# Spare-row layout of the paired-chunk scatter: separate overflow rows per staging slot in pairs_dram, with the offset tables and region bases that go with it

A Trainium2 kernel in raw Bass, reviewed for correctness before it was run.

## The reference

~~~python
import numpy as np
import jax
import jax.numpy as jnp
def _softmax(x, axis=-1):
    return jax.nn.softmax(x, axis=axis)
def _gelu(x):
    return jax.nn.gelu(x, approximate=True)
def _silu(x):
    return jax.nn.silu(x)
def _sigmoid(x):
    return jax.nn.sigmoid(x)
def _layernorm(x, axis=-1, eps=1e-05):
    m = jnp.mean(x, axis=axis, keepdims=True)
    v = jnp.var(x, axis=axis, keepdims=True)
    return (x - m) / jnp.sqrt(v + eps)
def _scatter_add(tgt, idx, src, axis=0):
    return tgt.at[idx].add(src)
def _segment_sum(src, seg, n):
    return jax.ops.segment_sum(src, seg, n)
kernel_name = 'mk_gnn_preln_d1_gnn_r32_bc9a25'
def setup_inputs(seed: int=0):
    np.random.seed(seed)
    _w = jnp.asarray
    def _rec_inputs():
        import jax
        import jax.numpy as jnp
        _gk = jax.random.key(seed)
        x = -0.0005121 + 1.001 * jax.random.normal(jax.random.fold_in(_gk, 1), (3125, 64), jnp.float32)
        _s = jax.random.randint(jax.random.fold_in(_gk, 2), (25000,), 0, 3125, jnp.int32)
        _d = jax.random.randint(jax.random.fold_in(_gk, 3), (25000,), 0, 3125, jnp.int32)
        _loop = jnp.arange(3125, dtype=jnp.int32)
        src = jnp.concatenate([_s, _d, _loop])
        dst = jnp.concatenate([_d, _s, _loop])
        _o = jnp.argsort(dst, stable=True)
        src = src[_o]
        dst = dst[_o]
        edge_attr_64 = 0.000189758 + 1.00013 * jax.random.normal(jax.random.fold_in(_gk, 12), (53125, 64), jnp.float32)
        return (x, src, dst, edge_attr_64)
    x, src, dst, edge_attr_64 = _rec_inputs()
    def _L0_gnn_setup():
        import jax, jax.numpy as jnp
        import numpy as np
        N_NODES = 50000
        N_EDGES = 25000
        IN_NODE = 64
        IN_EDGE = 64
        HIDDEN = 128
        OUT_NODE = 64
        def _linear_params(key, fan_in, fan_out):
            k1, k2 = jax.random.split(key)
            bound = 1.0 / np.sqrt(fan_in)
            W = jax.random.uniform(k1, (fan_out, fan_in), jnp.float32, -bound, bound)
            b = jax.random.uniform(k2, (fan_out,), jnp.float32, -bound, bound)
            return (W, b)
        key = jax.random.key(seed)
        ks = jax.random.split(key, 10)
        src_node_features = jax.random.normal(ks[0], (N_NODES, IN_NODE), jnp.float32)
        edge_index = jax.random.randint(ks[1], (2, N_EDGES), 0, N_NODES, dtype=jnp.int32).astype(jnp.int64)
        edge_attr = jax.random.normal(ks[2], (N_EDGES, IN_EDGE), jnp.float32)
        u = jax.random.normal(ks[3], (1, 16), jnp.float32)
        batch = jnp.zeros((N_NODES,), jnp.int64)
        W1a, b1a = _linear_params(ks[4], IN_NODE + IN_EDGE, HIDDEN)
        W1b, b1b = _linear_params(ks[5], HIDDEN, OUT_NODE)
        W2a, b2a = _linear_params(ks[6], IN_NODE + OUT_NODE, HIDDEN)
        W2b, b2b = _linear_params(ks[7], HIDDEN, OUT_NODE)
        Wr, br = _linear_params(ks[8], OUT_NODE + IN_NODE, OUT_NODE)
        return {'src_node_features': src_node_features, 'edge_index': edge_index, 'edge_attr': edge_attr, 'u': u, 'batch': batch, 'W1a': W1a, 'b1a': b1a, 'W1b': W1b, 'b1b': b1b, 'W2a': W2a, 'b2a': b2a, 'W2b': W2b, 'b2b': b2b, 'Wr': Wr, 'br': br}
    _L0_gnn_all = _L0_gnn_setup()
    _L0_gnn_in = {k: v for k, v in _L0_gnn_all.items() if k in ('u', 'W1a', 'b1a', 'W1b', 'b1b', 'W2a', 'b2a', 'W2b', 'b2b', 'Wr', 'br')}
    del _L0_gnn_all
    return {'x': x, 'src': src, 'dst': dst, 'edge_attr_64': edge_attr_64, 'L0_gnn_u': _L0_gnn_in['u'], 'L0_gnn_W1a': _L0_gnn_in['W1a'], 'L0_gnn_b1a': _L0_gnn_in['b1a'], 'L0_gnn_W1b': _L0_gnn_in['W1b'], 'L0_gnn_b1b': _L0_gnn_in['b1b'], 'L0_gnn_W2a': _L0_gnn_in['W2a'], 'L0_gnn_b2a': _L0_gnn_in['b2a'], 'L0_gnn_W2b': _L0_gnn_in['W2b'], 'L0_gnn_b2b': _L0_gnn_in['b2b'], 'L0_gnn_Wr': _L0_gnn_in['Wr'], 'L0_gnn_br': _L0_gnn_in['br']}
def reference(x, src, dst, edge_attr_64, L0_gnn_u, L0_gnn_W1a, L0_gnn_b1a, L0_gnn_W1b, L0_gnn_b1b, L0_gnn_W2a, L0_gnn_b2a, L0_gnn_W2b, L0_gnn_b2b, L0_gnn_Wr, L0_gnn_br):
    import jax
    import jax.numpy as jnp
    def _L0_gnn_ref(src_node_features, edge_index, edge_attr, u, batch, W1a, b1a, W1b, b1b, W2a, b2a, W2b, b2b, Wr, br):
        import jax, jax.numpy as jnp
        import numpy as np
        N_NODES = 50000
        N_EDGES = 25000
        IN_NODE = 64
        IN_EDGE = 64
        HIDDEN = 128
        OUT_NODE = 64
        def _linear_params(key, fan_in, fan_out):
            k1, k2 = jax.random.split(key)
            bound = 1.0 / np.sqrt(fan_in)
            W = jax.random.uniform(k1, (fan_out, fan_in), jnp.float32, -bound, bound)
            b = jax.random.uniform(k2, (fan_out,), jnp.float32, -bound, bound)
            return (W, b)
        n_nodes = src_node_features.shape[0]
        row, col = (edge_index[0], edge_index[1])
        msg = jnp.concatenate([src_node_features[col], edge_attr], axis=1)
        h = jax.nn.relu(msg @ W1a.T + b1a)
        h = h @ W1b.T + b1b
        sums = jax.ops.segment_sum(h, row, num_segments=n_nodes)
        counts = jax.ops.segment_sum(jnp.ones((h.shape[0],), h.dtype), row, num_segments=n_nodes)
        agg = sums / jnp.maximum(counts, 1.0)[:, None]
        z = jnp.concatenate([src_node_features, agg], axis=1)
        z = jax.nn.relu(z @ W2a.T + b2a)
        z = z @ W2b.T + b2b
        out = jnp.concatenate([z, src_node_features], axis=1) @ Wr.T + br
        return out
    edge_index = jnp.stack([src, dst])
    batch0 = jnp.zeros((3125,), jnp.int32)
    h = jnp.maximum(_layernorm(x, axis=-1), 0.0)
    x = x + _L0_gnn_ref(h, edge_index, edge_attr_64, L0_gnn_u, batch0, L0_gnn_W1a, L0_gnn_b1a, L0_gnn_W1b, L0_gnn_b1b, L0_gnn_W2a, L0_gnn_b2a, L0_gnn_W2b, L0_gnn_b2b, L0_gnn_Wr, L0_gnn_br)
    return x
_drawn_inputs = setup_inputs
def setup_inputs(seed=0):
    import zlib
    import numpy as np
    out = dict(_drawn_inputs(seed))
    spreads = {}
    factors = {'edge_attr_64': 8.0,
     'L0_gnn_W1a': 8.0,
     'L0_gnn_b1a': 31.231,
     'L0_gnn_W1b': 8.0,
     'L0_gnn_b1b': 60.644,
     'L0_gnn_b2a': 28.118,
     'L0_gnn_b2b': 11.325,
     'L0_gnn_br': 4.42}
    for name, (base, spread) in spreads.items():
        noise = np.random.default_rng([zlib.crc32(name.encode()), seed]).standard_normal(out[name].shape)
        drawn = base * np.exp(spread * noise) if base else spread * noise
        out[name] = jnp.asarray(drawn.astype(out[name].dtype))
    for name, factor in factors.items():
        out[name] = (out[name] * factor).astype(out[name].dtype)
    return out
~~~

## The kernel before

This version failed with a data race:

~~~text
RaceCondition: Single-core race (core 0)
WRITE(pairs_dram) without proper synchronization with prior op WRITE(pairs_dram) that updates chunk_rows_scattered_0 to 16, but this WRITE only waited on chunk_rows_scattered_0 >= 0. Both are SDMA packets (numbered per (queue, engine) ring, over the whole run, in the order their producers registered them): prior is packet #64 on SWDGE queue 0 (qPoolDynamic) engine 14; current is packet #68 on SWDGE queue 0 (qPoolDynamic) engine 14: same ring (engine 14), but no packet from #64 up to (not including) #68 carries DMB or WB, and a bit on the later packet itself orders nothing before it. Remedy: DM [cut]
Prior Instruction I-759 :  PL DMACopy out=[dt.float32@pairs_dram_set:[[288, 28800], [1, 288]]] in=[dt.float32@pay2_set:[[3456, 128], [1, 288]], dt.int32@pos_c_set:[[12, 128], [1, 1]], R[Pool_last_index_757]] queue=qPoolDynamic mode=Copy oob_is_err=True cce_op=AluOpType.bypass single_packet=False ant_dge_precooked=False  update:S[chunk_rows_scattered_0]+=16
Current Instruction I-772 :  PL DMACopy out=[dt.float32@pairs_dram_set:[[288, 28800], [1, 288]]] in=[dt.float32@pay2_set+1152:[[3456, 128], [1, 288]], dt.int32@pos_c_set+4:[[12, 128], [1, 1]], R[Pool_last_index_770]] queue=qPoolDynamic mode=Copy oob_is_err=True cce_op=AluOpType.bypass single_packet=False ant_dge_precooked=False  update:S[chunk_rows_scattered_1]+=16
~~~

Parts that the change does not touch are left out, as marked.

~~~python
import math
from contextlib import ExitStack
import concourse.bass as bass
from concourse import mybir
ORDER = "OOOO" + "CCO" * 4 + "CO" * 4 + "OOOO"
TILE_A, TILE_B = 116, 115
LEADS = dict(O=17, C=21)
def lane_edges(E):
    lanes, e = [], 0
    for kind in ORDER:
        for fill in (128,) * 16 if kind == "O" else (TILE_A, TILE_B) * 8:
            lanes += [e + p if p < fill and e + p < E else -1 for p in range(128)]
            e += fill
    assert e >= E
    return lanes
def gnn_layer(nc, x_chunks, x, src_cols, dst, dst_blocks, dst_cols, edges_T, edges_rows, w_early, w_late, out):
    f32, i32, bf16, f32r = mybir.dt.float32, mybir.dt.int32, mybir.dt.bfloat16, mybir.dt.float32r
    ALU, ACT, AX = mybir.AluOpType, mybir.ActivationFunctionType, mybir.AxisListType
    N, D = x.shape
    HID = 128
    EP = edges_T.shape[1]
    GE, BE, K = 1024, 512, 8
    NG, NBK, NP = EP // GE, EP // BE, EP // GE // 2
    E_REAL = 53125
    NB, BN = 25, 125
    NQ, PK = NB + 1, 2 * K
    WS, HB = 64, 512
    KW = GE // HB
    PER_NODE = 17
    assert N * PER_NODE == E_REAL and NP == len(ORDER)
    UNIT, UNITS = TILE_A + TILE_B, K // 2
    assert (UNIT + NB) // 2 <= 128
    O_PAIRS = [i for i in range(NP) if ORDER[i] == "O"]
    C_PAIRS = [i for i in range(NP) if ORDER[i] == "C"]
    C_GROUPS = [2 * i + v for i in C_PAIRS for v in (0, 1)]
    BLOCK = [HB if kind == "O" else 2 * UNIT for kind in ORDER]
    LEAD = [LEADS[kind] for kind in ORDER]
    EDGE0 = [2 * KW * sum(BLOCK[:i]) for i in range(NP + 1)]
    RUNS = [i for i in range(NP) if i == 0 or ORDER[i] != ORDER[i - 1]] + [NP]
    KT = [K] * NG
    for v in (0, 1):
        KT[NG - 2 + v] = min(K, max(0, -(-(E_REAL - EDGE0[NP - 1] - v * GE) // 128)))
    LG = NG if KT[NG - 1] else NG - 1
    O_GROUPS = [g for g in range(LG) if ORDER[g // 2] == "O"]
    assert O_PAIRS[-1] == NP - 1 and KT[NG - 2] > 0
    PARTS = [UNITS if g in C_GROUPS else -(-KT[g] * 2 // K) for g in range(LG)]
    PART0 = [sum(PARTS[:g]) for g in range(LG + 1)]
    def window(i, c):
        return round((EDGE0[i] + c * BLOCK[i]) / PER_NODE) - LEAD[i]
    PAD_L, PAD_R = 32, 112
    SEEN = WS - 2
# ... lines 52 to 54 left out
    MAGIC = 1.5 * 2 ** 23
    EPS = 1e-5
    PAIRS = [5, 5, 2, 2, 2]
    PAIRED = [5, 5, 2]
    NPH, NCP = len(PAIRS), len(PAIRED)
    STARTS = [sum(PAIRS[:ph]) for ph in range(NPH + 1)]
    assert STARTS[-1] == len(O_PAIRS)
    FIRST_GROUP = [2 * O_PAIRS[STARTS[ph]] for ph in range(NPH)] + [NG]
    C_STARTS = [sum(PAIRED[:p]) for p in range(NCP + 1)]
    assert C_STARTS[-1] == len(C_PAIRS)
    FIRST_PAIRED = [2 * C_PAIRS[C_STARTS[p]] for p in range(NCP)]
    END_GROUP = [2 * O_PAIRS[STARTS[ph + 1] - 1] + 2 for ph in range(NPH)] + [2 * C_PAIRS[C_STARTS[p + 1] - 1] + 2 for p in range(NCP)]
    def expected(ph):
        edges = sum(min(E_REAL, EDGE0[i + 1]) - EDGE0[i] for i in O_PAIRS[STARTS[ph]:STARTS[ph + 1]])
        return edges / NB
    C = [math.ceil((expected(ph) + 3.8 * math.sqrt(expected(ph))) / 128) for ph in range(NPH)]
    ROOM = [min(C[ph] * 128, 32 * math.ceil((C[ph] * 128 - expected(ph) + 4.5 * math.sqrt(expected(ph))) / 32)) for ph in range(NPH)]
    LEAST = [C[ph] * 128 - ROOM[ph] for ph in range(NPH)]
    assert all(0 < ROOM[ph] <= min(256, C[ph] * 128) for ph in range(NPH))
    BEGIN = [sum(C[:ph]) * NB * 128 for ph in range(NPH)]
    SLOTS = sum(C) * NB * 128
    SPILL = 2 * GE * max(PAIRS)
    RW, SW = HID + 16, HID + 2
    MARK, ONE, DEST = HID, HID + 1, HID + 2
    HW = DEST + 1
    CR = 3
    CU = UNITS * len(C_GROUPS)
    c_mean = [2 * UNITS * pairs * (UNIT / NB / 2 + 0.25) for pairs in PAIRED]
    c_dev = [math.sqrt(2 * UNITS * pairs * (UNIT / NB / 4 + 0.0625)) for pairs in PAIRED]
    CT = [math.ceil((c_mean[p] + 3.8 * c_dev[p]) / 128) for p in range(NCP)]
    C_CAP = [tiles * 128 for tiles in CT]
    C_BEGIN = [UNITS * 128 + NB * sum(C_CAP[:p]) for p in range(NCP)]
    C_ROOM = [min(C_CAP[p], 32 * math.ceil((C_CAP[p] - c_mean[p] + 4.5 * c_dev[p]) / 32)) for p in range(NCP)]
    C_LEAST = [C_CAP[p] - C_ROOM[p] for p in range(NCP)]
    assert all(0 < room <= 256 for room in C_ROOM)
    C_SLOTS = C_BEGIN[-1] + NB * C_CAP[-1] + CU * 128
    assert C_SLOTS < 2 ** 15
    XR, PR = 2, 2
    MIDDLE = 127.5
    SCALE = 256
    TB = C + [2 * tiles for tiles in CT]
    X_PARTS = [(0, 2), (2, 9), (9, NB)]
    HALVES = [(0, 112), (112, BN)]
    CLEAR_PIECES = [(0, 7), (7, 13), (13, 19), (19, NB)]
    PAIRS_BEFORE_CLEAR = 2
    CLEAR_FROM = 6
    ACT_FROM = 6
    EB, DB, WB, PB = 3, 4, 2, 4
    TPR = 12
    BUSY = 20
    RR = 4
    Z_BUCKETS, H_BUCKETS = 4, 4
    AFTER_PHASE = [4, 4, 2, 2, 0, 4, 3, 2]
    sum_rounds = []
    for ph in sorted(range(NPH + NCP), key=lambda ph: END_GROUP[ph] + AFTER_PHASE[ph]):
        m = min(512 // SW, TPR // TB[ph])
        for b0 in range(0, NB, m):
            sum_rounds.append(("sum", ph, b0, min(m, NB - b0)))
    tail_rounds = [v for v in sum_rounds if v[1] == NPH - 1]
    node_rounds = [("check", 0, 0, 0)]
    node_rounds += [("h", 0, b, min(H_BUCKETS, NB - b)) for b in range(0, NB, H_BUCKETS)]
    node_rounds += [("z", 0, b, min(Z_BUCKETS, NB - b)) for b in range(0, NB, Z_BUCKETS)]
    def matmuls(v):
        kind, ph, b0, m = v
        return m * TB[ph] if kind == "sum" else 5
    ROUNDS_FROM, FULL_FROM, EARLY_SHARE, MOST = 7, 10, 10, 32
    SHARES = dict(OO=25, CO=12, OC=14, CC=2)
    FIRST_BAD = 2 + 2 * (NPH + NCP)
# ... lines 123 to 125 left out
    def ready(v, g):
        kind, ph = v[:2]
        return kind != "sum" or g >= END_GROUP[ph] + AFTER_PHASE[ph]
    room = 0
    for g in range(LG):
# ... lines 131 to 151 left out
    NT0 = len(rounds) - len(tail_rounds)
    sum_no = {r: n for n, r in enumerate(r for r, v in enumerate(rounds) if v[0] == "sum")}
    perm_no = {r: n for n, r in enumerate(r for r, v in enumerate(rounds) if v[0] == "perm")}
    taken_by = [sum(v[0] != "perm" for v in rounds[:r + 1]) for r in range(len(rounds))]
    copied_by = [sum(v[0] == "perm" for v in rounds[:r + 1]) for r in range(len(rounds))]
    round_of = {n: r for r, n in sum_no.items()}
    first_round = [min(r for r, v in enumerate(rounds) if v[0] == "sum" and v[1] == ph) for ph in range(NPH + NCP)]
    perm_rounds = [[rounds.index(("perm", c, half, 0)) for half in range(2)] for c in range(len(C_GROUPS))]
    last_perm = [halves[1] for halves in perm_rounds]
    def last_touch(r):
        kind, ph, b0, m = rounds[r]
        return max([q for q in range(r) if rounds[q][0] == "sum" and rounds[q][2] < b0 + m and b0 < rounds[q][2] + rounds[q][3]],
                   default=None)
    with ExitStack() as ctx:
        def sb(name, shape, dt=f32):
            return ctx.enter_context(nc.sbuf_tensor(name, shape, dt))
        def sem(name):
            return ctx.enter_context(nc.semaphore(name))
# ... lines 170 to 221 left out
        region_fill = sb("region_fill", [1, NQ])
        dstb = sb("dstb", [128, DB // 2, GE], i32)
        eo = sb("eo", [128, EB, GE])
        pw = sb("pw", [128, WB, KW, HID])
        pay = sb("pay", [128, PB, K, RW])
        rows = sb("rows", [128, RR, TPR, RW])
        oh2 = sb("oh2", [128, 2, TPR, BN])
        flat_oh2 = oh2[:].rearrange("p r t i -> p (r t i)")
        beside = flat_oh2[0:1, 0:4 * NP * KW].rearrange("p (m v e) -> p m v e", m=2, v=2)
        slot_no = flat_oh2[:, 0:256]
        staged = xs[0:TILE_A].rearrange("p b f -> p (b f)")[:, 0:XR * K * D].rearrange("p (r k f) -> p r k f", r=XR, f=D)
        x_hi = sb("x_hi", [TILE_A, XR, K, 128], f32r)
        x_lo = sb("x_lo", [TILE_A, XR, K, 128], f32r)
        perm = sb("perm", [TILE_A, PR, 4, 256], f32r)
        moved = sb("moved", [128, 2, 512])
        pwx = sb("pwx", [128, 2, KW, HW])
        near_c = sb("near_c", [128, NP, KW])
        place_one = sb("place_one", [128, 1])
        dst_x = sb("dst_x", [128, 2, PK])
        pay2 = sb("pay2", [128, CR, UNITS, 2 * RW])
        pos_c = sb("pos_c", [128, CR, UNITS], i32)
        spare = sb("spare", [128, UNITS])
        unit_first = sb("unit_first", [128, PK])
        src_b = sb("src_b", [128, PK], bf16)
        bucket_bt = sb("bucket_bt", [128, NB, PK], bf16)
        eq_c = sb("eq_c", [128, NB, PK], bf16)
        picked = slot_t[:].rearrange("p k b -> p (k b)")[:, 0:NB * PK].rearrange("p (b k) -> p b k", b=NB)
        wx = sb("wx", [128, 2, PK])
        slot_x = sb("slot_x", [128, 2, PK])
        dest_x = sb("dest_x", [128, 2, PK])
        unit_row = sb("unit_row", [128, K + 1, 2])
        unit_p = sb("unit_p", [128, 2])
        bucket_p = sb("bucket_p", [128, 1])
        steps = sb("steps", [UNITS * NB, 2, NB, PK + 1], bf16)
        rows_m = sb("rows_m", [UNITS * NB, 2])
        rows_b = sb("rows_b", [UNITS * NB, 2, 128], bf16)
        c_first = sb("c_first", [33, NCP, NB])
        sums = sb("sums", [BN, NB, SW])
        flat_eo = eo[:].rearrange("p u e -> p (u e)")[0:BN]
        tot = flat_eo[:, 0:6 * SW].rearrange("p (q v w) -> p q v w", q=2, v=3)
        cnt = sb("cnt", [BN, 2, 3, 4])
        sbar = flat_eo[:, 1024:1024 + 6 * HID].rearrange("p (q v w) -> p q v w", q=2, v=3)
        flat_pay2 = pay2[:].rearrange("p r u w -> p (r u w)")
        sbarT, zt, z1T = (flat_pay2[:, k * 6 * BN:(k + 1) * 6 * BN].rearrange("p (q n) -> p q n", q=2) for k in range(3))
        ot = xs
        slots_dram = nc.dram_tensor("slots_dram", (SLOTS + SPILL + 2 * GE, RW), f32, kind="Internal").ap()
        pairs_dram = nc.dram_tensor("pairs_dram", (C_SLOTS, 2 * RW), f32, kind="Internal").ap()
        proj_dram = nc.dram_tensor("proj_dram", (N, HID), f32, kind="Internal").ap()
        flat_rows = rows[:].rearrange("p r t w -> p (r t w)")
        NS = NB * (PK + 1)
        steps_a, steps_b = (flat_rows[0:UNITS * NB, k * NS:(k + 1) * NS].rearrange("p (b t) -> p b t", b=NB) for k in range(2))
        node_row = flat_rows[:, 0:NB * BN]
        s_row = flat_rows[:, NB * BN:NB * BN + SW]
# ... lines 275 to 282 left out
        bank = ctx.enter_context(nc.psum_tensor("bank", [128, 8, 512], f32))
        RANK_ALL = bank[:, 6, 0:(PK + 1) * NQ].rearrange("p (k b) -> p k b", b=NQ)
        RANK = RANK_ALL[:, 0:PK, :]
        marks_near, marks_all, buckets_near, slots_near = bank[:, 3, 0:BN], bank[:, 3, 0:128], bank[:, 3, 128:128 + NQ], bank[:, 3, 256:512]
        HIDDEN_BANKS, Z_BANKS = 3, (2, 6)
# ... lines 288 to 301 left out
        S = {k: sem(v) for k, v in names.items()}
# ... lines 303 to 312 left out
        s_sc = [sem(f"rows_scattered_{u}") for u in range(PB)]
        s_cfill = [sem(f"chunk_regions_cleared_{p}") for p in range(NCP)]
        s_sc2 = [sem(f"chunk_rows_scattered_{u}") for u in range(CR)]
        s_rows = [sem(f"regions_loaded_{u}") for u in range(RR)]
        L = {k: sem("slow_" + k) for k in ("ea", "pg", "H", "r", "hot", "use", "acc", "sums", "stage", "iota", "gate", "p", "pe", "pj",
# ... lines 318 to 320 left out
        def region(ph, b, m):
            if ph >= NPH:
                p = ph - NPH
                first = C_BEGIN[p] + b * C_CAP[p]
                return pairs_dram[first:first + m * C_CAP[p], :].rearrange("(v p t) w -> p v (t w)", p=128, t=CT[p])
            first = BEGIN[ph] + b * C[ph] * 128
            return slots_dram[first:first + m * C[ph] * 128, :].rearrange("(v p t) w -> p v (t w)", p=128, t=C[ph])
# ... lines 328 to 341 left out
        ONES_EARLY = X_PARTS[0][1] * BN
# ... lines 343 to 354 left out
        NJ = len(tails)
        OUT_AT = [3, 6, NJ - 2, NJ]
        OUT_PARTS = [HALVES, HALVES, [(0, BN)], [(0, BN)]]
        block = ctx.enter_context(nc.Block())
        @block.sync
        def _(sp):
# ... lines 361 to 438 left out
            for g in range(3, LG):
# ... lines 440 to 445 left out
                for ph in range(1, NPH):
                    piece = len(CLEAR_PIECES) - (FIRST_GROUP[ph] - g) // 2
                    if g % 2 == 0 and 0 <= piece < len(CLEAR_PIECES):
                        clear(ph, piece)
                for p in range(1, NCP):
                    piece = len(CLEAR_PIECES) - (FIRST_PAIRED[p] - g) // 2
                    if g % 2 == 0 and 0 <= piece < len(CLEAR_PIECES):
# ... lines 453 to 475 left out
            for upto, parts in zip(OUT_AT, OUT_PARTS):
# ... lines 477 to 480 left out
                lo = hi
            sp.wait_ge(S["out"], 16 * sum(len(parts) for parts in OUT_PARTS))
            sp.wait_ge(S["flag"], 1)
            is_bad = sp.value_load(flag[0:1, 0:1], min_val=0, max_val=1)
# ... lines 485 to 493 left out
        def _(pool):
            G = nc.gpsimd
            def count(t, pattern, first, down):
                return G.iota(t, pattern=pattern, base=first, channel_multiplier=down, allow_small_or_imprecise_dtypes=True)
            G.memset(ident[:], 0.0).then_inc(S["id"], 1)
            count(place[:], [[0, 1]], 0, 1).then_inc(S["ones"], 1)
            def lanes_from(n):
                i0, i1 = RUNS[n], RUNS[n + 1]
                return count(lane[:, i0:i1, :], [[2 * KW * BLOCK[i0], i1 - i0], [BLOCK[i0], KW]], EDGE0[i0] - PER_NODE * LEAD[i0], 0)
            lanes_from(0).then_inc(S["lane"], 1)
            pool.wait_ge(S["id"], 1)
            G.affine_select(out=ident[:], in_=ident[:], compare_op=ALU.not_equal, fill=1.0, base=0,
                            pattern=[[-1, 128]], channel_multiplier=1).then_inc(S["id"], 1)
            pool.wait_ge(S["id"], 2)
            G.memset(ones_row[:], 1.0).then_inc(S["ones"], 1)
            G.memset(hT[D:D + 1, 0:ONES_EARLY], 1.0).then_inc(S["ones"], 1)
            pool.wait_ge(S["ones"], 3)
            count(bucket_row[:], [[1, NQ]], 0, 0).then_inc(S["const"], 1)
            G.memset(all_rows[:], 1.0).then_inc(S["const"], 1)
            G.memset(below[:], 1.0)
            for ph in range(NPH):
                count(base[:, ph, 0:NB], [[C[ph] * 128, NB]], BEGIN[ph], 0)
            G.memset(base[:, :, NB:NQ], float(SLOTS + SPILL)).then_inc(S["id"], 1)
            pool.wait_ge(S["id"], 3)
            G.affine_select(out=below[:], in_=below[:], compare_op=ALU.is_gt, fill=0.0, base=0,
                            pattern=[[1, 128]], channel_multiplier=-1).then_inc(S["const"], 1)
            for n in range(1, len(RUNS) - 1):
                last = lanes_from(n)
            last.then_inc(S["lane"], 1)
            count(marks[:], [[1, 128]], 1, 0).then_inc(S["const"], 1)
            count(slot_no.rearrange("p (h s) -> p h s", h=2), [[1, 2], [2, 128]], 0, 0)
            count(spare[:], [[128, UNITS]], 0, 1)
            count(unit_first[:], [[0, 2], [128, UNITS], [0, 2]], 0, 0)
            count(unit_row[:], [[1, K + 1], [0, 2]], 0, 0)
            for p in range(NCP):
                last = count(c_first[:, p, :], [[C_CAP[p], NB]], C_BEGIN[p], 0)
            last.then_inc(S["late"], 1)
            pool.wait_ge(S["pad"], 1)
            for g in range(LG):
                if g in C_GROUPS:
                    c = C_GROUPS.index(g)
                    u = c % CR
                    if c % 2 == 0 and c // 2 in C_STARTS:
                        pool.wait_ge(s_cfill[C_STARTS.index(c // 2)], 16 * len(CLEAR_PIECES))
                    pool.wait_ge(S["ev"], made(g))
                    for k in range(UNITS):
                        pool.indirect_dma_start(out=pairs_dram[:, :], out_offset=bass.IndirectOffsetOnAxis(ap=pos_c[:, u, k:k + 1], axis=0),
                                                in_=pay2[:, u, k, :], in_offset=None, bounds_check=None).then_inc(s_sc2[u], 16)
                    continue
                n = O_GROUPS.index(g)
                u = n % PB
                if n == 2 * PAIRS_BEFORE_CLEAR:
                    pool.wait_ge(s_fill[0], 16 * len(CLEAR_PIECES))
                if n and n % 2 == 0 and n // 2 in STARTS:
# ... lines 548 to 568 left out
        def _(dve):
            V = nc.vector
# ... lines 571 to 575 left out
            def center(part):
                b0, b1 = X_PARTS[part]
                dve.wait_ge(s_x[part], 16 * len(HALVES))
                link(V.tensor_reduce(stat[:, 0, b0:b1], xs[:, b0:b1, :], axis=AX.X, op=ALU.add))
                link(V.tensor_scalar(stat[:, 0, b0:b1], stat[:, 0, b0:b1], 1.0 / D, None, ALU.mult))
                V.tensor_tensor(xc[:, b0:b1, :], xs[:, b0:b1, :], stat[:, 0, b0:b1].unsqueeze(2).to_broadcast((BN, b1 - b0, D)),
                                ALU.subtract).then_inc(S["xc"], 1)
            def variance(part):
                b0, b1 = X_PARTS[part]
                dve.wait_ge(S["sq"], part + 1)
                link(V.tensor_reduce(stat[:, 1, b0:b1], ot[:, b0:b1, :], axis=AX.X, op=ALU.add))
                V.tensor_scalar(stat[:, 1, b0:b1], stat[:, 1, b0:b1], 1.0 / D, EPS, ALU.mult, ALU.add).then_inc(S["var"], 1)
            def make_h(part):
                b0, b1 = X_PARTS[part]
# ... lines 590 to 592 left out
                V.tensor_tensor(h[:, b0:b1, :], xc[:, b0:b1, :], stat[:, 3, b0:b1].unsqueeze(2).to_broadcast((BN, b1 - b0, D)),
                                ALU.mult).then_inc(S["h"], 1)
            V.memset(zeros[:, 0:2 * RW], 0.0).then_inc(S["zero"], 1)
            V.memset(hT_all[:, 0:PAD_L], 0.0)
# ... lines 597 to 602 left out
            variance(0)
            link(V.tensor_scalar(lane[:, 0:RUNS[1], :], lane[:, 0:RUNS[1], :], 1.0 / PER_NODE, MAGIC, ALU.mult, ALU.add))
            link(V.tensor_scalar(lane[:, 0:RUNS[1], :], lane[:, 0:RUNS[1], :], -MAGIC, place[:], ALU.add, ALU.add))
            dve.wait_ge(s_src, 16)
# ... lines 607 to 645 left out
            def split_row(parts, row, unit, ready):
                link(V.tensor_scalar(parts[:], row, MAGIC * unit, -MAGIC * unit, ALU.add, ALU.add))
                V.tensor_tensor(parts[32:33, :], row[32:33, :], parts[32:33, :], ALU.subtract).then_inc(ready, 1)
            def late_lanes():
                dve.wait_ge(S["lane"], 2)
# ... lines 651 to 653 left out
                link(V.tensor_scalar(place_one[:], place[:], 1.0, None, ALU.add))
                V.tensor_scalar(near_c[:], lane[:], place_one[:], None, ALU.subtract)
                V.tensor_scalar(minus_lane[:], lane[:], -1.0, None, ALU.mult).then_inc(S["ml"], 1)
            def chunk_marks():
                dve.wait_ge(S["late"], 1)
                V.memset(pay2[:].rearrange("p r u (h w) -> p (r u h) w", w=RW)[:, :, SW:RW], 0.0)
                V.tensor_copy(bucket_bt[:], bucket_row[:, 0:NB].unsqueeze(2).to_broadcast((128, NB, PK)))
                link(V.tensor_scalar(c_first[:], c_first[:], float(SCALE), None, ALU.mult))
                split_row(c_parts, c_first[:, 0, :], 2 * SCALE * SCALE, S["cw"])
                V.tensor_scalar(slots_near, slot_no, -MIDDLE, None, ALU.add)
                V.memset(x_lo[:].bitcast(f32), 0.0)
                link(V.memset(pwx[:], 0.0))
                for s in range(2):
                    V.tensor_scalar(pwx[:, s, :, MARK], place[:].to_broadcast((128, KW)), float(WS * s + SEEN), None, ALU.is_equal)
                    V.tensor_scalar(pwx[:, s, :, DEST], place[:].to_broadcast((128, KW)), float(WS * s + SEEN + 1), None, ALU.is_equal)
                V.tensor_scalar(pwx[:, 0, :, ONE], place[:].to_broadcast((128, KW)), SEEN - 0.5, None, ALU.is_lt)
                link(V.tensor_scalar(pwx[:, 1, :, ONE], place[:].to_broadcast((128, KW)), WS - 0.5, None, ALU.is_gt))
                V.scalar_tensor_tensor(pwx[:, 1, :, ONE], place[:].to_broadcast((128, KW)), WS + SEEN - 0.5, pwx[:, 1, :, ONE], ALU.is_lt, ALU.mult
                                       ).then_inc(S["xw"], 1)
                link(V.tensor_scalar(bucket_p[:], place[:], 1.0 / UNITS, 0.5 / UNITS - 0.5, ALU.mult, ALU.add))
                link(V.tensor_scalar(bucket_p[:], bucket_p[:], MAGIC, -MAGIC, ALU.add, ALU.add))
                link(V.scalar_tensor_tensor(unit_p[:, 0:1], bucket_p[:], -float(UNITS), place[:], ALU.mult, ALU.add))
                link(V.tensor_scalar(unit_p[:, 0:1], unit_p[:, 0:1], 2.0, None, ALU.mult))
                link(V.tensor_scalar(unit_p[:, 1:2], unit_p[:, 0:1], 1.0, None, ALU.add))
            def chunk_steps(q):
                UB = UNITS * NB
                units = unit_row[0:UB].rearrange("p u s -> p (u s)")[:, 0:PK + 1].unsqueeze(1).to_broadcast((UB, NB, PK + 1))
                buckets = bucket_row[0:UB, 0:NB].unsqueeze(2).to_broadcast((UB, NB, PK + 1))
                link(V.tensor_scalar(steps_a, units, unit_p[0:UB, q:q + 1], 2.0 - SCALE, ALU.is_equal, ALU.mult))
                V.tensor_scalar(steps_b, buckets, bucket_p[0:UB, :], float(SCALE), ALU.is_equal, ALU.mult)
                link(V.scalar_tensor_tensor(steps_a, buckets, bucket_p[0:UB, :], steps_a, ALU.is_gt, ALU.mult))
                link(V.scalar_tensor_tensor(steps_b, units, unit_p[0:UB, q:q + 1], steps_b, ALU.is_gt, ALU.mult))
                link(V.tensor_tensor(steps[:, q], steps_a, steps_b, ALU.add))
            def chunk_rows(r):
# ... lines 688 to 691 left out
                V.tensor_tensor(dst_x[:, n % 2, :].rearrange("p (v c t) -> p v c t", v=2, c=KW),
                                dst_all[:, 2 * K * i:2 * K * i + PK].rearrange("p (v c t) -> p v c t", v=2, c=KW),
                                near_c[:, i, :].unsqueeze(1).unsqueeze(3).to_broadcast((128, 2, KW, K // KW)), ALU.subtract)
                link(V.tensor_copy(src_b[:], srcq[:, 2 * i:2 * i + 2, :].rearrange("p g k -> p (g k)")))
                V.tensor_tensor(eq_c[:], src_b[:].unsqueeze(1).to_broadcast((128, NB, PK)), bucket_bt[:], ALU.is_equal).then_inc(S["eqc"], 1)
            def features(c):
# ... lines 698 to 700 left out
                dve.wait_ge(S["xhi"], c + 1)
                dest = dest_x[0:TILE_A, pair, lanes]
                link(V.tensor_copy(hi[:, :, e + SEEN + 1], dest))
                V.tensor_tensor(lo[:, :, e + SEEN + 1], dest, hi[:, :, e + SEEN + 1].bitcast(f32), ALU.subtract)
                V.tensor_tensor(hi[:, :, e:e + SEEN], marks_all[0:TILE_A, e:e + SEEN].unsqueeze(1).to_broadcast((TILE_A, K, SEEN)),
                                dst_x[0:TILE_A, pair, lanes].unsqueeze(2).to_broadcast((TILE_A, K, SEEN)), ALU.is_equal)
                V.tensor_tensor(lo[:, :, edges_in(c)], staged[:, c % XR], hi[:, :, edges_in(c)].bitcast(f32), ALU.subtract).then_inc(S["xp"], 1)
            def unit_onehots(r):
                kind, c, half, _ = rounds[r]
                n = perm_no[r]
                if half == 0:
                    features(c)
                if n >= PR:
                    dve.wait_ge(S["ag"], unit_round[n - PR] + 1)
                k = K * (c % 2) + 4 * half
                V.tensor_tensor(perm[:, n % PR], slots_near[0:TILE_A].unsqueeze(1).to_broadcast((TILE_A, 4, 256)),
                                slot_x[0:TILE_A, c // 2 % 2, k:k + 4].unsqueeze(2).to_broadcast((TILE_A, 4, 256)), ALU.is_equal).then_inc(S["ohp"], 1)
            def take_row_counts(r):
                dve.wait_ge(S["ag"], r + 1)
                V.tensor_scalar(rows_m[:], bank[0:UNITS * NB, 4 + r % 2, 0:2], 0.5 + 2.0 ** -10, MAGIC, ALU.mult, ALU.add).then_inc(S["tk"], 1)
                dve.wait_ge(S["tk"], taken_by[r])
                V.tensor_scalar(rows_b[:], rows_m[:].unsqueeze(2).to_broadcast((UNITS * NB, 2, 128)), -MAGIC, None, ALU.add).then_inc(S["rb"], 1)
            def take_chunk_ranks(r):
                kind, n, _, _ = rounds[r]
                W = bank[:, 4 + r % 2, 0:NB * (PK + 1)].rearrange("p (b t) -> p b t", t=PK + 1)
                dve.wait_ge(S["ag"], r + 1)
                link(V.tensor_copy(c_carry[:], W[0:33, :, PK]))
                V.scalar_tensor_tensor(picked[:], W[:, :, 0:PK], -MIDDLE, eq_c[:], ALU.add, ALU.mult).then_inc(S["tk"], 1)
                dve.wait_ge(S["tk"], taken_by[r])
                link(V.tensor_reduce(wx[:, 0, :], picked[:].rearrange("p b t -> p t b"), axis=AX.X, op=ALU.add))
                link(V.tensor_scalar(wx[:, 1, :], wx[:, 0, :], MAGIC * SCALE, -MAGIC * SCALE, ALU.add, ALU.add))
                link(V.tensor_tensor(slot_x[:, n % 2, :], wx[:, 0, :], wx[:, 1, :], ALU.subtract))
                V.scalar_tensor_tensor(dest_x[:, n % 2, :], wx[:, 1, :], 1.0 / SCALE, unit_first[:], ALU.mult, ALU.subtract)
                if n + 1 not in C_STARTS:
                    split_row(c_parts, c_carry[:], 2 * SCALE * SCALE, S["cw"])
                    return
                p = C_STARTS.index(n + 1) - 1
                check_chunks(p)
                if p + 1 < NCP:
                    split_row(c_parts, c_first[:, p + 1, :], 2 * SCALE * SCALE, S["cw"])
            def onehot(n):
                dve.wait_ge(s_dst[n % DB], 16 * (n // DB + 1))
                if n >= EB:
                    dve.wait_ge(S["H"], made(O_GROUPS[n - EB]))
                for a in range(KW):
                    p = node_half(n)
                    V.tensor_scalar(eo[p, n % EB, a * HB:(a + 1) * HB], dstb[p, n % DB // 2, a * HB:(a + 1) * HB],
                                    lane[p, O_GROUPS[n] // 2, a:a + 1], None, ALU.is_equal).then_inc(S["oh"], 1)
            def hots(r):
                kind, ph, b0, m = rounds[r]
                if kind == "ccount":
                    chunk_rows(r)
                if kind == "perm":
                    unit_onehots(r)
                if kind != "sum":
                    return
                if r >= 2:
# ... lines 758 to 766 left out
            def take(r):
# ... lines 768 to 777 left out
                dve.wait_ge(S["ag"], r + 1)
                if kind == "sum":
                    if last_touch(r) is None:
                        dve.wait_ge(S["sz"], 1)
# ... lines 782 to 790 left out
                else:
                    seen = bank[0:1, 4 + r % 2, 0:2 * NBK].rearrange("p (m i v c) -> p m v i c", m=2, v=2, c=KW)
                    near = lane[0:1, :, :]
                    for v in range(2):
                        V.tensor_tensor(beside[:, 0, v, :].rearrange("p (i c) -> p i c", c=KW), seen[:, 0, v], near, ALU.subtract)
                        last = V.tensor_tensor(beside[:, 1, v, :].rearrange("p (i c) -> p i c", c=KW), near, seen[:, 1, v], ALU.subtract)
                    last.then_inc(S["tk"], 1)
                    dve.wait_ge(S["tk"], taken_by[r])
# ... lines 799 to 930 left out
            with dve.If(is_bad > 0):
# ... lines 932 to 953 left out
                for b in range(NB):
# ... lines 955 to 958 left out
                    step(V.tensor_scalar(cnt[:, 0, 0, 3:4], sums[:, b, MARK:ONE], 0.5, None, ALU.is_lt))
                    V.tensor_scalar(sbar[:, 0, 0, :], sums[:, b, 0:HID], cnt[:, 0, 0, 2:3], None, ALU.mult).then_inc(L["mean"], 1)
                    dve.wait_ge(L["meanT"], b + 1)
                    V.tensor_copy(s_miss[:, 0:BN], bank[0:1, 1, 0:BN])
# ... lines 963 to 968 left out
        def _(act):
            A = nc.scalar
# ... lines 971 to 1003 left out
            def relu(g):
# ... lines 1005 to 1008 left out
                for half in range(PARTS[g]):
                    part = PART0[g] + half
                    k0, k1 = half * K // 2, min(KT[g], (half + 1) * K // 2)
                    act.wait_ge(S["H"], part + 1)
                    A.activation(pay[:, u, k0:k1, 0:HID], bank[:, part % HIDDEN_BANKS, 0:(k1 - k0) * HID].rearrange("p (k h) -> p k h", h=HID),
                                 ACT.Relu).then_inc(S["ev"], 1)
            def onehot(n):
# ... lines 1016 to 1022 left out
                for half in range(PARTS[g]):
                    for a in range(half * KW // 2, (half + 1) * KW // 2):
                        last = A.activation(eo[p, n % EB, a * HB:(a + 1) * HB], dstb[p, n % DB // 2, a * HB:(a + 1) * HB], ACT.Square,
                                            bias=minus_lane[p, g // 2, a:a + 1])
                    last.then_inc(S["sqo"], 1)
                    act.wait_ge(S["sqo"], 2 * (n - ACT_FROM) + half + 1)
                    e = eo[p, n % EB, half * GE // 2:(half + 1) * GE // 2]
                    A.activation(e, e, ACT.Relu, scale=-1.0, bias=one[p, :]).then_inc(S["oha"], 1)
            def round_features(c):
                act.wait_ge(s_xe[c % XR], 16 * (c // XR + 1))
                if c >= XR:
                    act.wait_ge(S["ag"], last_perm[c - XR] + 1)
                A.copy(x_hi[:, c % XR, :, ones_in(c) + SEEN], mark[0:TILE_A, C_GROUPS[c], :])
                A.copy(x_hi[:, c % XR, :, edges_in(c)], staged[:, c % XR]).then_inc(S["xhi"], 1)
            def copy_moved(r):
                n = perm_no[r]
                if n >= 2:
                    kind, c, half, _ = rounds[unit_round[n - 2]]
                    act.wait_ge(S["H"], PART0[C_GROUPS[c]] + 2 * half + 2)
                act.wait_ge(S["ag"], r + 1)
                A.copy(moved[:, n % 2, :], bank[:, 4 + r % 2, :]).then_inc(S["ep"], 1)
            def relu_unit(c, u):
                part = PART0[C_GROUPS[c]] + u
                if u == 0 and c >= CR:
                    act.wait_ge(s_sc2[c % CR], chunk_scatters_of(c % CR, c))
                act.wait_ge(S["H"], part + 1)
                A.activation(pay2[:, c % CR, u, :].rearrange("p (h w) -> p h w", w=RW)[:, :, 0:SW],
                             bank[:, part % HIDDEN_BANKS, 0:2 * HW].rearrange("p (h w) -> p h w", w=HW)[:, :, 0:SW], ACT.Relu)
                A.activation(pos_c[:, c % CR, u:u + 1], bank[:, part % HIDDEN_BANKS, DEST:DEST + 1], ACT.Identity, bias=spare[:, u:u + 1]
                             ).then_inc(S["ev"], 1)
            def late_weights():
                act.wait_ge(S["wm"], 1)
                A.copy(wc[:], bank[:, 4, 0:HID])
                A.copy(w2r[:], bank[:, 4, 128:128 + D])
                A.activation(z_bias[:], bank[:, 4, 192:193], ACT.Identity, bias=b2a)
                A.activation(v_row[:], bank[0:1, 4, 320:320 + HID], ACT.Identity, scale=-1.0)
                A.copy(wl[D:D + 1, 576:576 + D], bank[D:D + 1, 4, 256:256 + D]).then_inc(S["we"], 1)
                act.wait_ge(S["we"], 1)
            squares(0)
            deviation(0)
            evacuate_hT(0)
            copy_window(0)
            copy_window(1)
            relu(0)
            relu(1)
            squares(1)
            deviation(1)
            evacuate_hT(1)
            copy_window(2)
            copy_window(3)
# ... lines 1073 to 1078 left out
            for g in range(3, LG):
                if g in C_GROUPS:
# ... lines 1081 to 1085 left out
                    for r in perm_rounds[c]:
                        copy_moved(r)
                    for u in range(UNITS):
                        relu_unit(c, u)
                else:
# ... lines 1091 to 1146 left out
        def _(pe):
            T = nc.tensor
            I = ident
# ... lines 1150 to 1174 left out
            def ranks_from(j):
# ... lines 1176 to 1180 left out
                else:
                    pe.wait_ge(S["rkd"], j - sum(b <= j for b in STARTS[1:]))
                    T.matmul(RANK_ALL, two_rows[:], row_parts[:].unsqueeze(1).to_broadcast((33, PK + 1, NQ)), start=True, stop=True, skip_group_check=True)
            pe.wait_ge(S["ones"], 3)
# ... lines 1185 to 1201 left out
            def hidden(g):
# ... lines 1203 to 1208 left out
                for k in range(KT[g]):
                    a, part = k * KW // K, PART0[g] + k * 2 // K
                    if k % (K // 2) == 0 and part >= HIDDEN_BANKS:
                        pe.wait_ge(S["ev"], part - HIDDEN_BANKS + 1)
                    if k % (K // KW) == 0:
                        if n < ACT_FROM:
# ... lines 1215 to 1221 left out
            def paired_hidden(c, half):
# ... lines 1223 to 1229 left out
                for u in (2 * half, 2 * half + 1):
                    part = PART0[g] + u
                    pe.wait_ge(S["ev"], part - HIDDEN_BANKS + 1)
                    for side in range(2):
                        first = 256 * (u % 2) + 128 * side
# ... lines 1235 to 1237 left out
            def sum_round(r):
# ... lines 1239 to 1271 left out
                elif kind == "crank":
                    pe.wait_ge(S["rb"], ph + 1)
                    pe.wait_ge(S["cw"], ph + 1)
                    W = o[:, 0:NB * (PK + 1)].rearrange("p (b t) -> p b t", t=PK + 1)
# ... lines 1276 to 1406 left out
def kernel(**inputs):
# ... lines 1408 to 1413 left out
    N, D = x.shape
    E = src.shape[0]
    lanes = np.array(lane_edges(E))
    real = lanes >= 0
    EP = lanes.size
# ... lines 1419 to 1443 left out
    for name, a in host.items():
        a = np.ascontiguousarray(a)
        arrays[f"in_{name}"] = a
        args.append(nc.dram_tensor(f"in_{name}", a.shape, mybir.dt.from_np(a.dtype), kind="ExternalInput").ap())
    args.append(nc.dram_tensor("out_0", x.shape, mybir.dt.float32, kind="ExternalOutput").ap())
# ... lines 1449 to 1452 left out
~~~

## The change

Rows of a paired chunk that hold no edge are scattered to spare rows at the front of `pairs_dram`, and until now every chunk used the same `UNITS * 128` of them. The change gives each of the `CR` staging slots its own block of spare rows, so chunks in flight together write disjoint rows. `spare` and `unit_first` gain a slot dimension, the DVE and ACT pick the entry for the chunk's slot, and `C_BEGIN` moves up to make room.

~~~diff
--- before.py
+++ after.py
@@ -82,9 +82,9 @@
     c_mean = [2 * UNITS * pairs * (UNIT / NB / 2 + 0.25) for pairs in PAIRED]
     c_dev = [math.sqrt(2 * UNITS * pairs * (UNIT / NB / 4 + 0.0625)) for pairs in PAIRED]
     CT = [math.ceil((c_mean[p] + 3.8 * c_dev[p]) / 128) for p in range(NCP)]
     C_CAP = [tiles * 128 for tiles in CT]
-    C_BEGIN = [UNITS * 128 + NB * sum(C_CAP[:p]) for p in range(NCP)]
+    C_BEGIN = [CR * UNITS * 128 + NB * sum(C_CAP[:p]) for p in range(NCP)]
     C_ROOM = [min(C_CAP[p], 32 * math.ceil((C_CAP[p] - c_mean[p] + 4.5 * c_dev[p]) / 32)) for p in range(NCP)]
     C_LEAST = [C_CAP[p] - C_ROOM[p] for p in range(NCP)]
     assert all(0 < room <= 256 for room in C_ROOM)
     C_SLOTS = C_BEGIN[-1] + NB * C_CAP[-1] + CU * 128
@@ -239,10 +239,10 @@
         place_one = sb("place_one", [128, 1])
         dst_x = sb("dst_x", [128, 2, PK])
         pay2 = sb("pay2", [128, CR, UNITS, 2 * RW])
         pos_c = sb("pos_c", [128, CR, UNITS], i32)
-        spare = sb("spare", [128, UNITS])
-        unit_first = sb("unit_first", [128, PK])
+        spare = sb("spare", [128, CR, UNITS])
+        unit_first = sb("unit_first", [128, CR, PK])
         src_b = sb("src_b", [128, PK], bf16)
         bucket_bt = sb("bucket_bt", [128, NB, PK], bf16)
         eq_c = sb("eq_c", [128, NB, PK], bf16)
         picked = slot_t[:].rearrange("p k b -> p (k b)")[:, 0:NB * PK].rearrange("p (b k) -> p b k", b=NB)
@@ -521,10 +521,12 @@
                 last = lanes_from(n)
             last.then_inc(S["lane"], 1)
             count(marks[:], [[1, 128]], 1, 0).then_inc(S["const"], 1)
             count(slot_no.rearrange("p (h s) -> p h s", h=2), [[1, 2], [2, 128]], 0, 0)
-            count(spare[:], [[128, UNITS]], 0, 1)
-            count(unit_first[:], [[0, 2], [128, UNITS], [0, 2]], 0, 0)
+            count(spare[:], [[128 * UNITS, CR], [128, UNITS]], 0, 1)
+            for q in range(CR):
+                for v in range(2):
+                    count(unit_first[:, q, K * v:K * v + K], [[128, UNITS], [0, 2]], 128 * UNITS * ((2 * q + v) % CR), 0)
             count(unit_row[:], [[1, K + 1], [0, 2]], 0, 0)
             for p in range(NCP):
                 last = count(c_first[:, p, :], [[C_CAP[p], NB]], C_BEGIN[p], 0)
             last.then_inc(S["late"], 1)
@@ -729,9 +731,9 @@
                 dve.wait_ge(S["tk"], taken_by[r])
                 link(V.tensor_reduce(wx[:, 0, :], picked[:].rearrange("p b t -> p t b"), axis=AX.X, op=ALU.add))
                 link(V.tensor_scalar(wx[:, 1, :], wx[:, 0, :], MAGIC * SCALE, -MAGIC * SCALE, ALU.add, ALU.add))
                 link(V.tensor_tensor(slot_x[:, n % 2, :], wx[:, 0, :], wx[:, 1, :], ALU.subtract))
-                V.scalar_tensor_tensor(dest_x[:, n % 2, :], wx[:, 1, :], 1.0 / SCALE, unit_first[:], ALU.mult, ALU.subtract)
+                V.scalar_tensor_tensor(dest_x[:, n % 2, :], wx[:, 1, :], 1.0 / SCALE, unit_first[:, n % CR, :], ALU.mult, ALU.subtract)
                 if n + 1 not in C_STARTS:
                     split_row(c_parts, c_carry[:], 2 * SCALE * SCALE, S["cw"])
                     return
                 p = C_STARTS.index(n + 1) - 1
@@ -1047,9 +1049,9 @@
                     act.wait_ge(s_sc2[c % CR], chunk_scatters_of(c % CR, c))
                 act.wait_ge(S["H"], part + 1)
                 A.activation(pay2[:, c % CR, u, :].rearrange("p (h w) -> p h w", w=RW)[:, :, 0:SW],
                              bank[:, part % HIDDEN_BANKS, 0:2 * HW].rearrange("p (h w) -> p h w", w=HW)[:, :, 0:SW], ACT.Relu)
-                A.activation(pos_c[:, c % CR, u:u + 1], bank[:, part % HIDDEN_BANKS, DEST:DEST + 1], ACT.Identity, bias=spare[:, u:u + 1]
+                A.activation(pos_c[:, c % CR, u:u + 1], bank[:, part % HIDDEN_BANKS, DEST:DEST + 1], ACT.Identity, bias=spare[:, c % CR, u:u + 1]
                              ).then_inc(S["ev"], 1)
             def late_weights():
                 act.wait_ge(S["wm"], 1)
                 A.copy(wc[:], bank[:, 4, 0:HID])
~~~

## The check

The check is the build for the chip, then a run in the instruction-level simulator with its race detector on. The run must end, and the outputs must be finite and agree with the reference within bounds. The ways it can end:

A. it passes
B. a data race: two accesses to the same memory (SBUF, PSUM or DRAM) that nothing orders, a PSUM bank conflict among them
C. a semaphore race: a wait that different increments can meet, or an increment or clear that is not ordered with a wait and can change what the wait sees
D. deadlock or hang: instructions wait on each other for ever, whether the build finds the cycle, the simulator stops, or the run times out
E. NaN or inf turns up in an output or on the way
F. wrong values: finite, but they differ from the reference by more than the check allows
G. a read of memory that was never written or still holds another tile's data, or an access out of bounds
H. the build refuses the kernel: no space, an operand or instruction that the hardware rules do not allow, or a check of the builder such as low-precision accumulation
I. the chip stops the program with an error

## The review, before the run

**The old race.** The report pairs `pay2` offset 0 with offset 1152 = 4·288 floats: chunk 0 unit 0 against chunk 1 unit 0. The four scatters of chunk 0 did not conflict with one another. So the detector compares rows actually written, and the clash fits empty rows, where DEST is 0 and `pos_c` is just `spare`.

**Spare rows now.** `[[128 * UNITS, CR], [128, UNITS]]` with one per partition gives 512·q + 128·u + p, at most 1024 + 384 + 127 = 1535. `C_BEGIN[0]` is 3·4·128 = 1536, so spare and real rows do not meet. Chunks c, c+1 and c+2 use different q.

**Reuse of a spare block, c against c+3.** `act.wait_ge(s_sc2[c % CR], chunk_scatters_of(c % CR, c))` precedes `relu_unit` for unit 0. ACT then raises `ev`, and Pool waits `made(g)` before scattering. The later write therefore follows the earlier completion, provided the hidden helper counts all 4·16 = 64 per earlier chunk. The same wait protects `pay2` and `pos_c`.

**The two tables must cancel.** The DVE subtracts `unit_first[:, n % CR, :]` and ACT adds `spare[:, c % CR, u:u + 1]`. Pair n holds chunks c = 2n+v, with v selecting lanes K·v to K·v+7. The table at q = n%3 uses (2q+v)%3, which equals (2n+v)%3 = c%3. Checks: n=1 gives slots 2, 0 for chunks 2, 3; n=2 gives 1, 2 for chunks 4, 5. Inside a slice, `[[128, UNITS], [0, 2]]` gives 8 values, two tiles per unit, as before.

**Real rows.** Each bucket and unit takes ceil(count/2) rows from a running counter, and every such row has a first edge that supplies DEST. A unit needs at most (231+25)/2 = 128 rows, so real rows stay distinct.

**Range.**
- A real DEST is at least 1536 − 1408 − 127 = 1, the same lower bound as the old 512 − 384 − 127.
- `C_CAP` is [256, 256, 128]. `C_SLOTS` goes from 28800 (matching the report) to 29824, below the asserted 2^15.
- 29824·256 is about 7.63 M, below 2^23, so the `MAGIC * SCALE` rounding stays exact.
- `split_row` parts stay small: the high part is at most about 58 units of 131072, and the low part is at most 256 steps of 256.
- Pad lanes get DEST = −`unit_first`. Their `slot_x` is 0, which never equals a half-integer in `slots_near`, so the one-hot drops them.

**Ordering of the new iotas.** All of them precede `last.then_inc(S["late"], 1)` on Pool. DVE waits on it in `chunk_marks`, and ACT reaches `spare` only behind `S["H"]`, which depends on that DVE work. No semaphore count changes.

**Shapes.** `unit_first[:, n % CR, :]` is [128, 16] like `wx[:, 1, :]`. The bias slice is [128, 1]. The iota pattern matches the slice by element count, as the old call did.

**Regions.** `region` and the `c_first` iota derive from `C_BEGIN`, so loads and running counters move together. The clear and `check_chunks` bodies are not shown and would have to use the same base.

**SBUF.** `spare` grows by 32 B and `unit_first` by 128 B per partition. The heavy aliasing (`slot_no` in `oh2`, `sbarT` in `pay2`, `staged` in `xs`) suggests little room, but 160 B is small.

**Least trusted.** The previous run stopped at chunk 1. Slot reuse from chunk 3 on, the loads of the paired regions and the late reuse of `pay2` as `sbarT`, `zt` and `z1T` were therefore not exercised by that run. The wait behind `chunk_scatters_of` is the most important hidden line. Another unordered access there, or a wrong value in the paired sums, is the main remaining way to fail.

Chances: A 62%, B 13%, C 2%, D 4%, E 1%, F 9%, G 3%, H 5%, I 1%.

Forecast: A

## The result

The version passed the check. It also gave the right result on a Trainium2 chip.

## Why

**What was racing.** In the earlier report the prior write reads `pay2_set` and signals `chunk_rows_scattered_0`. The current one reads `pay2_set+1152` with `pos_c_set+4` and signals `chunk_rows_scattered_1`. Since 1152 is 4·288, these are unit 0 of staging slots 0 and 1.

Both slots took empty-row destinations from one table. `bias=spare[:, u:u + 1]` gave row 128u + p whatever the slot. An empty row has DEST 0, so two chunks in flight could name the same spare row. Pool does not wait for one chunk's scatter before issuing the next. The Trainium skill's page "DMA: Bandwidth & Descriptors" says writes on the same engine and queue are not ordered, and that the completion semaphore is what gives order.

**Why the chunks are now disjoint.** `count(spare[:], [[128 * UNITS, CR], [128, UNITS]], 0, 1)` gives 512q + 128u + p. The slots own rows 0–511, 512–1023 and 1024–1535. The region base `CR * UNITS * 128` is 1536, so no spare row falls in a region. Had the base stayed at 512, the spare rows of slots 1 and 2 would have covered 1024 region rows. With `C_CAP[0]` = 256 those are the first four buckets (not run).

**What orders reuse of one slot.** Chunk c + 3 returns to chunk c's spare rows, payload and positions. In code order the holder is chunk c's scatter on Pool, which increments `s_sc2[u]`. The later user is ACT in `relu_unit`, which runs `act.wait_ge(s_sc2[c % CR], chunk_scatters_of(c % CR, c))` before unit 0. Pool scatters the new chunk only after `pool.wait_ge(S["ev"], made(g))`. There are 24 paired chunks over three slots, so each slot is used eight times. The run went through all of them without a report.

**Why real rows did not move wrongly.** DVE subtracts `unit_first` and ACT adds `spare` back, so both must use the same slot. Pair n holds chunks 2n and 2n + 1. The table is indexed by `n % CR` and filled with `128 * UNITS * ((2 * q + v) % CR)`. With CR equal to 3, (2(n%3) + v)%3 equals (2n + v)%3, which is c%3.

The six values for n = 0, 1, 2 are slots 0, 1; 2, 0; 1, 2. A table that used q alone would have given chunk 1 block 0 on DVE and block 1 on ACT. Its real rows would then land 512 rows too far (not run).

**Numbers.** The shift adds 1024 rows: 28800, as in the old report, becomes 29824. That passes `assert C_SLOTS < 2 ** 15`. Scaled by 256 it is 7,634,944, below 2^23, where fp32 still holds half-integers, so the row and the half-integer slot part that `MAGIC * SCALE` separates stay exact.

**Initialisation.** All the new iotas come before `last.then_inc(S["late"], 1)`, and `chunk_marks` waits on that semaphore. No increment count changed.

**What decides it.** The version before stopped on this race. This change, which moves only spare rows, their offsets and the region base, passes. That fits shared spare rows as the whole cause.

**What is not settled.** The body of `chunk_scatters_of`, the body of the clears and the waits before the region loads are not shown; Pool's wait on `s_cfill` is. That they are right rests on the passing run. Whether the old overlap could have changed a result was not run, since the simulator stopped there.

## On a chip

A simulator pass leaves open the real timing of scatters in flight together; the Trainium skill's page "DMA: Bandwidth & Descriptors" says that sharing an engine or queue does not order two DMAs, and that the ordering a kernel author has is the completion semaphore. Here one chip run also gave the right result. That other timings would do so too rests on the code, through the disjoint spare rows and the `s_sc2` wait.

## The review in hindsight

The forecast was right. Two steps decided it. The first identified the racing pair from the offset 1152 = 4·288 and saw that units within one chunk had not clashed, which pointed at `spare` rows keyed by unit alone. The second checked that "(2q+v)%3, which equals (2n+v)%3 = c%3", so that the subtraction on DVE and the addition on ACT cancel for every chunk.

The range step also held. Spare rows end at 1535, regions start at 1536, and the old `C_SLOTS` was reproduced as 28800.

The 13% on another data race came from code past the first stop, where the earlier run gave no evidence, and from the hidden `chunk_scatters_of`. That was a fair reserve, and the review named it as such. One statement was an inference and not a reading: that "ACT reaches `spare` only behind `S["H"]`, which depends on that DVE work". The PE side of that chain is only partly printed. The run bears it out.

## What to carry to other kernels

When scatters in flight together send their empty rows to dummy destinations, check that no two of them can name the same dummy row, for instance by giving each staging slot its own, and that reuse of a slot waits for its earlier scatter's semaphore; the race detector counts dummy rows like any others. When an offset is subtracted on one engine and added back on another, write out the slot index both sides use over a full period and check that they agree. Then check that every base, capacity and exact-integer bound moved with the enlarged dummy area.
